# A change to a kernel

A Trainium2 kernel in raw Bass. Each change is traced through the code before it is run; then its result is given, and at the end why.

## The inputs

From the reference program:

~~~python
kernel_name = 'mk_adj_preln_d1_adj_512_30dd0a'
_drawn_inputs = setup_inputs
def setup_inputs(seed: int = 0):
    np.random.seed(seed)
    _w = jnp.asarray
    def _rec_inputs():
        import jax
        import jax.numpy as jnp
        _gk = jax.random.key(seed)
        x = -0.0002928 + 1 * jax.random.normal(jax.random.fold_in(_gk, 1), (16, 1024, 512), jnp.float32)
        _a = jax.random.bernoulli(jax.random.fold_in(_gk, 2), 0.03125, (1024, 1024))
        _af = _a.astype(jnp.float32)
        adj = _af
        return x, adj
    x, adj = _rec_inputs()
    def _L0_gnn_setup():
        import jax, jax.numpy as jnp
        import numpy as np
        B, N, D, H = (4, 2048, 512, 8)
        HD = D // H
        key = jax.random.key(seed)
        ks = jax.random.split(key, 10)
        x = jax.random.normal(ks[0], (B, N, D), dtype=jnp.float32)
        adj = (jax.random.uniform(ks[1], (N, N)) < 0.1).astype(jnp.float32)
        s = 1.0 / np.sqrt(D)
        Wq = jax.random.normal(ks[2], (D, D), dtype=jnp.float32) * s
        Wk = jax.random.normal(ks[3], (D, D), dtype=jnp.float32) * s
        Wv = jax.random.normal(ks[4], (D, D), dtype=jnp.float32) * s
        Wo = jax.random.normal(ks[5], (D, D), dtype=jnp.float32) * s
        bq = jnp.zeros((D,), jnp.float32)
        bk = jnp.zeros((D,), jnp.float32)
        bv = jnp.zeros((D,), jnp.float32)
        bo = jnp.zeros((D,), jnp.float32)
        return {'x': x, 'adj': adj, 'Wq': Wq, 'bq': bq, 'Wk': Wk, 'bk': bk, 'Wv': Wv, 'bv': bv, 'Wo': Wo, 'bo': bo}
    _L0_gnn_all = _L0_gnn_setup()
    _L0_gnn_in = {k: v for k, v in _L0_gnn_all.items() if k in ('Wq', 'bq', 'Wk', 'bk', 'Wv', 'bv', 'Wo', 'bo', )}
    del _L0_gnn_all
    return {
        "x": x,
        "adj": adj,
        "L0_gnn_Wq": _L0_gnn_in["Wq"],
        "L0_gnn_bq": _L0_gnn_in["bq"],
        "L0_gnn_Wk": _L0_gnn_in["Wk"],
        "L0_gnn_bk": _L0_gnn_in["bk"],
        "L0_gnn_Wv": _L0_gnn_in["Wv"],
        "L0_gnn_bv": _L0_gnn_in["bv"],
        "L0_gnn_Wo": _L0_gnn_in["Wo"],
        "L0_gnn_bo": _L0_gnn_in["bo"],
    }
def setup_inputs(seed=0):
    import zlib
    import numpy as np
    out = dict(_drawn_inputs(seed))
    spreads = {'L0_gnn_bq': (0.0, 0.8),
     'L0_gnn_bk': (0.0, 0.8),
     'L0_gnn_bv': (0.0, 0.1),
     'L0_gnn_bo': (0.0, 0.1)}
    factors = {}
    for name, (base, spread) in spreads.items():
        noise = np.random.default_rng([zlib.crc32(name.encode()), seed]).standard_normal(out[name].shape)
        drawn = base * np.exp(spread * noise) if base else spread * noise
        out[name] = jnp.asarray(drawn.astype(out[name].dtype))
    for name, factor in factors.items():
        out[name] = (out[name] * factor).astype(out[name].dtype)
    return out
~~~

## The kernel

This version passes the check below.

~~~python
from contextlib import ExitStack
import concourse.bass as bass
from concourse import mybir
ALU = mybir.AluOpType
ACT = mybir.ActivationFunctionType
F32 = mybir.dt.float32
F32R = mybir.dt.float32r
BF16 = mybir.dt.bfloat16
P = 128
EPS = 1e-5
NEG = 1e9
BIG = 2.0 ** 30
BANK = 512
MX_OF_STEP = [0, 2, 3, 3, 3, 3, 2, 0]
MROW_A_STEP, MROW_B_STEP = 5, 7
OUTS_OF_STEP = [[], [], [], [], [0], [1], [2], [3]]
PLACES = 3
SPLIT_STEPS = 6
class Shapes:
    def __init__(self, x, heads):
        self.B, self.N, self.D = x.shape
        self.H = heads
        self.HD = self.D // heads
        self.C = self.D // P
        self.T = self.N // P
        self.PAIRS = heads // 2
        self.HALVES = self.N // BANK
        assert self.HD == 64 and self.N == 1024 and self.D == BANK and self.PAIRS == self.C
def after(eng, sem, count):
    if isinstance(count, int) and count <= 0:
        return
    eng.wait_ge(sem, count)
def wait_apart(eng, sem, count, passed):
    eng.wait_ge(sem, count)
    eng.sem_inc(passed, 1)
def halves(n=2):
    return [(h, slice(h * BANK, (h + 1) * BANK)) for h in range(n)]
def project_stage(nc, sh, ctx_outer, io, scratch, keep):
    x, adj, Wq, bq, Wk, bk, Wv, bv, Wo, bo = io
    qk_d, v_d = scratch
    mask, maskT, Wo_hi, Wo_lo, bo_bc, ident, identb = keep
    B, C, T, PAIRS = sh.B, sh.C, sh.T, sh.PAIRS
    J = 2 * PAIRS
    with ExitStack() as ctx:
        def sb(name, shape, dt):
            return ctx.enter_context(nc.sbuf_tensor(name, shape, dt))
        def sem(name):
            return ctx.enter_context(nc.semaphore(name))
        W_hi = [sb(f"w{n}_hi", [P, C, sh.D], F32R) for n in "qkv"] + [Wo_hi]
        W_lo = [sb(f"w{n}_lo", [P, C, sh.D], F32R) for n in "qkv"] + [Wo_lo]
        xs = sb("xs", [P, T, sh.D], F32)
        adj_sb = sb("adj_sb", [P, 2, sh.N], F32)
        hT_hi = sb("hT_hi", [P, C, sh.N], F32R)
        hT_lo = sb("hT_lo", [P, C, sh.N], F32R)
        hi_out = sb("hi_out", [P, 2, sh.N], F32R)
        lo_out = sb("lo_out", [P, 2, sh.N], F32R)
        v_out = sb("v_out", [P, PAIRS, T, P], F32)
        bv_bc = sb("bv_bc", [P, sh.D], F32)
        bqk = sb("bqk", [P, PAIRS, 2], F32)
        stats = sb("stats", [P, T, 6], F32)
        mv = sb("mv", [P, T, 2], F32)
        ve = sb("ve", [P, T], F32)
        rv = sb("rv", [P, T], F32)
        y0 = sb("y0", [P, T], F32)
        t1 = sb("t1", [P, T], F32)
        t2 = sb("t2", [P, T], F32)
        t3 = sb("t3", [P, T], F32)
        rstd = sb("rstd", [P, T], F32)
        nmr = sb("nmr", [P, T], F32)
        tp = ctx.enter_context(nc.psum_tensor("tp", [P, 2, BANK], F32))
        qk_ps = ctx.enter_context(nc.psum_tensor("qk_ps", [P, 2, sh.N], F32))
        v_ps = ctx.enter_context(nc.psum_tensor("v_ps", [P, 2, BANK], F32))
        w_loaded = [sem(f"w_loaded{i}") for i in range(4)]
        bias_loaded = sem("bias_loaded")
        adj_loaded = [sem(f"adj_loaded{i}") for i in range(2)]
        x_loaded = sem("x_loaded")
        zeroed = sem("zeroed")
        ident_made = sem("ident_made")
        identb_made = sem("identb_made")
        bias_scaled = sem("bias_scaled")
        w_hi_made = sem("w_hi_made")
        w_lo_made = sem("w_lo_made")
        adj_turned = sem("adj_turned")
        maskT_made = sem("maskT_made")
        mask_made = sem("mask_made")
        ln_steps = sem("ln_steps")
        sqrt_made = sem("sqrt_made")
        stats_passed = sem("stats_passed")
        h_made = sem("h_made")
        h_turned = sem("h_turned")
        hT_hi_made = sem("hT_hi_made")
        hT_lo_made = sem("hT_lo_made")
        qk_ready = sem("qk_ready")
        qk_hi_made = sem("qk_hi_made")
        qk_lo_made = sem("qk_lo_made")
        v_ready = sem("v_ready")
        v_made = sem("v_made")
        qk_stored = [sem(f"qk_stored{i}") for i in range(2)]
        v_stored = sem("v_stored")
        v_flat = v_out[:, :, :, :].rearrange("p a t n -> p (a t n)").rearrange("p (w c n) -> p w c n", w=2, c=C)
        W_raw = [xs[:, 0:C, :], xs[:, C:2 * C, :], v_flat[:, 0], v_flat[:, 1]]
        W_scale = [1.0 / 8.0, 1.0, 1.0, 1.0]
        LN_OPS = 2 * T + 7
        block = ctx.enter_context(nc.Block())
        @block.sync
        def _(sp):
            for i, w in enumerate((Wq, Wk, Wv, Wo)):
                sp.dma_start(W_raw[i], w.rearrange("(c p) n -> p c n", p=P)).then_inc(w_loaded[i], 16)
            with nc.allow_non_contiguous_dma(reason="two vectors of 512, once"):
                sp.dma_start(bqk[:, :, 0], bq.rearrange("(c p) -> p c", p=P)).then_inc(bias_loaded, 16)
                sp.dma_start(bqk[:, :, 1], bk.rearrange("(c p) -> p c", p=P)).then_inc(bias_loaded, 16)
            sp.dma_start(bv_bc[:, :], bv.rearrange("(a n) -> a n", a=1).partition_broadcast(P)).then_inc(bias_loaded, 16)
            sp.dma_start(bo_bc[:, :], bo.rearrange("(a n) -> a n", a=1).partition_broadcast(P)).then_inc(bias_loaded, 16)
            for t in range(T):
                if t == 2:
                    sp.wait_ge(w_lo_made, 2)
                    sp.dma_start(xs[:, :, :], x[0].rearrange("(t p) n -> p t n", p=P)).then_inc(x_loaded, 16)
                after(sp, maskT_made, 2 * (t - 1))
                after(sp, mask_made, t - 1)
                sp.dma_start(adj_sb[:, t % 2, :], adj[t * P:(t + 1) * P, :]).then_inc(adj_loaded[t % 2], 16)
            def step(b, last):
                if not last:
                    sp.wait_ge(h_turned, b * T + T)
                    sp.dma_start(xs[:, :, :], x[b + 1].rearrange("(t p) n -> p t n", p=P)).then_inc(x_loaded, 16)
                for j in range(J):
                    sp.wait_ge(qk_hi_made, b * J + (j + 1))
                    sp.dma_start(qk_d[b, j // 2, 2 * (j % 2)], hi_out[:, j % 2, :].bitcast(F32)).then_inc(qk_stored[j % 2], 16)
                    sp.wait_ge(qk_lo_made, b * J + (j + 1))
                    sp.dma_start(qk_d[b, j // 2, 2 * (j % 2) + 1], lo_out[:, j % 2, :].bitcast(F32)).then_inc(qk_stored[j % 2], 16)
                sp.wait_ge(v_made, b * T + T)
                sp.dma_start(v_d[b].rearrange("a p n -> p a n"),
                             v_out[:, :, :, :].rearrange("p a t n -> p a (t n)")).then_inc(v_stored, 16)
            with sp.Fori(0, B - 1) as b:
                step(b, False)
            step(B - 1, True)
            for i in range(2):
                sp.wait_ge(qk_stored[i], 32 * (J // 2) * B)
            sp.wait_ge(v_stored, 16 * B)
        @block.gpsimd
        def _(pool):
            nc.gpsimd.memset(ident[:, :], 0.0).then_inc(zeroed, 1)
            pool.wait_ge(zeroed, 1)
            nc.gpsimd.affine_select(out=ident[:, :], in_=ident[:, :], compare_op=ALU.not_equal, fill=1.0, base=0,
                                    pattern=[[-1, P]], channel_multiplier=1).then_inc(ident_made, 1)
        @block.scalar
        def _(act):
            for i in range(4):
                act.wait_ge(w_loaded[i], 16)
                nc.scalar.mul(W_hi[i][:, :, :], W_raw[i], W_scale[i]).then_inc(w_hi_made, 1)
            def relu_ln(b):
                act.wait_ge(ln_steps, b * LN_OPS + 2 * T + 2)
                nc.scalar.activation(y0[:, :], rv[:, :], ACT.Sqrt).then_inc(sqrt_made, 1)
                act.wait_ge(ln_steps, b * LN_OPS + LN_OPS)
                for t in range(T):
                    nc.scalar.activation(xs[:, t, :], xs[:, t, :], ACT.Relu, bias=nmr[:, t:t + 1],
                                         scale=rstd[:, t:t + 1]).then_inc(h_made, 1)
            def step(b, last):
                for t in range(T):
                    act.wait_ge(h_turned, b * T + (t + 1))
                    nc.scalar.copy(hT_hi[:, :, t * P:(t + 1) * P],
                                   tp[:, t % 2, :].rearrange("p (c n) -> p c n", c=C)).then_inc(hT_hi_made, 1)
                for j in range(J):
                    act.wait_ge(qk_ready, b * J + (j + 1))
                    after(act, qk_stored[j % 2], b * (32 * (J // 2)) + 32 * (j // 2))
                    nc.scalar.activation(hi_out[:, j % 2, :], qk_ps[:, j % 2, :], ACT.Identity,
                                         bias=bqk[:, j // 2, j % 2:j % 2 + 1]).then_inc(qk_hi_made, 1)
                    if j == 3 and not last:
                        relu_ln(b + 1)
            act.wait_ge(bias_scaled, 1)
            relu_ln(0)
            first_then_loop(act, B, step)
        @block.vector
        def _(dve):
            for i in range(4):
                dve.wait_ge(w_hi_made, i + 1)
                nc.vector.scalar_tensor_tensor(out=W_lo[i][:, :, :].rearrange("p c n -> p (c n)"),
                                               in0=W_raw[i].rearrange("p c n -> p (c n)"), scalar=W_scale[i],
                                               in1=W_hi[i][:, :, :].bitcast(F32).rearrange("p c n -> p (c n)"),
                                               op0=ALU.mult, op1=ALU.subtract).then_inc(w_lo_made, 1)
            dve.wait_ge(bias_loaded, 64)
            nc.vector.tensor_scalar(bqk[:, :, 0], bqk[:, :, 0], W_scale[0], None, ALU.mult).then_inc(bias_scaled, 1)
            dve.wait_ge(ident_made, 1)
            nc.vector.tensor_copy(identb[:, :], ident[:, :]).then_inc(identb_made, 1)
            def layer_norm(b):
                at = b * LN_OPS
                dve.wait_ge(x_loaded, b * 16 + 16)
                for t in range(T):
                    nc.vector.bn_stats(stats[:, t, :], xs[:, t, :]).then_inc(ln_steps, 1)
                wait_apart(dve, ln_steps, at + T, stats_passed)
                for t in range(T):
                    nc.vector.bn_aggr(mv[:, t, :], stats[:, t, :]).then_inc(ln_steps, 1)
                dve.wait_ge(ln_steps, at + 2 * T)
                nc.vector.tensor_scalar(ve[:, :], mv[:, :, 1], EPS, None, ALU.add).then_inc(ln_steps, 1)
                dve.wait_ge(ln_steps, at + 2 * T + 1)
                nc.vector.reciprocal(rv[:, :], ve[:, :]).then_inc(ln_steps, 1)
                dve.wait_ge(sqrt_made, b + 1)
                nc.vector.tensor_tensor(t1[:, :], y0[:, :], y0[:, :], ALU.mult).then_inc(ln_steps, 1)
                dve.wait_ge(ln_steps, at + 2 * T + 3)
                nc.vector.tensor_tensor(t2[:, :], t1[:, :], ve[:, :], ALU.mult).then_inc(ln_steps, 1)
                dve.wait_ge(ln_steps, at + 2 * T + 4)
                nc.vector.tensor_scalar(t3[:, :], t2[:, :], -0.5, 1.5, ALU.mult, ALU.add).then_inc(ln_steps, 1)
                dve.wait_ge(ln_steps, at + 2 * T + 5)
                nc.vector.tensor_tensor(rstd[:, :], y0[:, :], t3[:, :], ALU.mult).then_inc(ln_steps, 1)
                dve.wait_ge(ln_steps, at + 2 * T + 6)
                nc.vector.scalar_tensor_tensor(out=nmr[:, :], in0=mv[:, :, 0], scalar=-1.0, in1=rstd[:, :],
                                               op0=ALU.mult, op1=ALU.mult).then_inc(ln_steps, 1)
            for t in range(T):
                for h in range(2):
                    dve.wait_ge(adj_turned, 2 * t + h + 1)
                    nc.vector.tensor_scalar(maskT[:, 4 * h:4 * h + 4, t * P:(t + 1) * P],
                                            v_ps[:, h, :].rearrange("p (k n) -> p k n", k=4), -1.0, None,
                                            ALU.add).then_inc(maskT_made, 1)
                nc.vector.tensor_scalar(mask[:, t, :], adj_sb[:, t % 2, :], -1.0, BIG, ALU.add,
                                        ALU.mult).then_inc(mask_made, 1)
                if t == 1:
                    layer_norm(0)
            def step(b, last):
                for t in range(T):
                    dve.wait_ge(hT_hi_made, b * T + (t + 1))
                    cols = slice(t * P, (t + 1) * P)
                    nc.vector.tensor_tensor(hT_lo[:, :, cols], tp[:, t % 2, :].rearrange("p (c n) -> p c n", c=C),
                                            hT_hi[:, :, cols].bitcast(F32), ALU.subtract).then_inc(hT_lo_made, 1)
                for j in range(J):
                    dve.wait_ge(qk_hi_made, b * J + (j + 1))
                    nc.vector.scalar_tensor_tensor(out=lo_out[:, j % 2, :], in0=qk_ps[:, j % 2, :],
                                                   scalar=bqk[:, j // 2, j % 2:j % 2 + 1],
                                                   in1=hi_out[:, j % 2, :].bitcast(F32), op0=ALU.add,
                                                   op1=ALU.subtract).then_inc(qk_lo_made, 1)
                    if j == 2 and not last:
                        layer_norm(b + 1)
                after(dve, v_stored, b * 16)
                for t in range(T):
                    dve.wait_ge(v_ready, b * T + (t + 1))
                    nc.vector.tensor_tensor(v_out[:, :, t, :], v_ps[:, t % 2, :].rearrange("p (a n) -> p a n", a=PAIRS),
                                            bv_bc[:, :].rearrange("p (a n) -> p a n", a=PAIRS),
                                            ALU.add).then_inc(v_made, 1)
            first_then_loop(dve, B, step)
        @block.tensor
        def _(pe):
            pe.wait_ge(ident_made, 1)
            for t in range(T):
                pe.wait_ge(adj_loaded[t % 2], 16 * (t // 2 + 1))
                for h in range(2):
                    after(pe, maskT_made, 2 * (t - 1) + h + 1)
                    for i in range(4):
                        kt = 4 * h + i
                        mm = pe.transpose(v_ps[:, h, i * P:(i + 1) * P], adj_sb[:, t % 2, kt * P:(kt + 1) * P], ident[:, :])
                    mm.then_inc(adj_turned, 1)
            pe.wait_ge(w_lo_made, 4)
            pe.wait_ge(maskT_made, 2 * T)
            def three_passes(out, lhs, rhs, n):
                for c in range(n):
                    for k, (l, r) in enumerate(((0, 0), (0, 1), (1, 0))):
                        mm = pe.matmul(out, lhs(l, c), rhs(r, c), start=(c == 0 and k == 0), stop=(c == n - 1 and k == 2))
                return mm
            hT = (hT_hi, hT_lo)
            def step(b, last):
                for t in range(T):
                    pe.wait_ge(h_made, b * T + (t + 1))
                    after(pe, hT_lo_made, b * T + (t - 1))
                    for c in range(C):
                        mm = pe.transpose(tp[:, t % 2, c * P:(c + 1) * P], xs[:, t, c * P:(c + 1) * P], ident[:, :])
                    mm.then_inc(h_turned, 1)
                for j in range(J):
                    w = (W_hi[j % 2], W_lo[j % 2])
                    after(pe, qk_lo_made, b * J + (j - 1))
                    for h, cols in halves():
                        if j == 0:
                            pe.wait_ge(hT_lo_made, b * T + 4 * (h + 1))
                        mm = three_passes(qk_ps[:, j % 2, cols],
                                          lambda l, c: w[l][:, c, (j // 2) * P:(j // 2 + 1) * P],
                                          lambda r, c: hT[r][:, c, cols], C)
                    mm.then_inc(qk_ready, 1)
                for t in range(T):
                    after(pe, v_made, b * T + (t - 1))
                    mm = three_passes(v_ps[:, t % 2, :], lambda l, c: hT[l][:, c, t * P:(t + 1) * P],
                                      lambda r, c: (W_hi[2], W_lo[2])[r][:, c, :], C)
                    mm.then_inc(v_ready, 1)
            first_then_loop(pe, B, step)
def first_then_loop(eng, count, step):
    step(0, False)
    with eng.Fori(1, count - 1) as b:
        step(b, False)
    step(count - 1, True)
def weave(base, more):
    out, done, seen = [], 0, 0
    slots = sum(item[0] in ("st", "mx", "w", "mrow") for item in base)
    for item in base:
        out.append(item)
        seen += item[0] in ("st", "mx", "w", "mrow")
        upto = len(more) * seen // slots
        out += more[done:upto]
        done = upto
    return out
def outs_of(units):
    items = []
    for u in units:
        items += [("bo", u)] + [("out", u, i, c) for i in (2 * u, 2 * u + 1) for c in range(4)]
        items += [("add", u), ("sty", u)] + ([("ldx", u + 2)] if u < 2 else [])
    return items
def slot_order(T, kind):
    j = 0
    if kind == "lead":
        items = [("load_v",), ("load",)]
        for hd in range(2):
            items += [("mx", j) for j in range(hd * T, hd * T + T)] + [("split", hd, i) for i in range(SPLIT_STEPS)]
        return items + [("mrow", 0), ("keep", 0), ("mrow", 1), ("keep", 1), ("rows_kept",)]
    if kind == "tail":
        return ([("ldx", 0), ("ldx", 1), ("w", 0, 0), ("w", 0, 1), ("copy_o",), ("sum",), ("ln",), ("exp_ln",), ("norm",),
                 ("high",), ("low",)] + outs_of(range(T // 2)) + [("stored",)])
    behind, ahead, outs = kind != "first", kind != "last", kind == "outs"
    items = [("ldx", 0), ("ldx", 1)] if outs else []
    split = []
    for s in range(T):
        pairs = [[("st", s, hd), ("exp", s, hd)] for hd in range(2)]
        acc = [("acc", s, hd) for hd in range(2)] if s else []
        w = [("w", s, h) for h in range(2)] if s or behind else []
        n_mx = MX_OF_STEP[s] if ahead else 0
        mx = [[("mx", j + i)] if i < n_mx else [] for i in range(4)]
        for i in range(4):
            if i < n_mx and (j + i) % T == T - 1:
                split = [("split", (j + i) // T, k) for k in range(SPLIT_STEPS)]
                if j + i == 2 * T - 1:
                    mx[i] += split
                    split = []
            elif i < n_mx and split:
                mx[i] += split[:2]
                split = split[2:]
        j += n_mx
        if s == 0 and behind:
            step = pairs[0] + pairs[1] + w + [("copy_o",)] + ([("load_v",)] if ahead else [])
        elif s == 0:
            step = pairs[0] + pairs[1] + [("load_v",)]
        elif s == 1 and behind:
            step = pairs[0] + pairs[1] + w[:1] + mx[0] + w[1:] + mx[1] + [("sum",), ("ln",), ("exp_ln",)] + acc
        elif s == 2 and behind:
            step = pairs[0] + mx[0] + pairs[1] + acc + mx[1] + w[:1] + mx[2] + w[1:] + mx[3]
        elif s == 3 and behind:
            step = pairs[0] + mx[0] + pairs[1] + [("norm",), ("high",), ("low",)] + acc + mx[1] + w[:1] + mx[2] + w[1:] + mx[3]
        elif s == MROW_B_STEP and ahead:
            step = (pairs[0][:1] + w[:1] + [("mrow", 1), ("keep", 1)] + pairs[0][1:] + pairs[1] + [("load",)] + w[1:] + acc)
        elif s == MROW_A_STEP and ahead:
            step = pairs[0] + mx[0] + pairs[1] + acc + mx[1] + w[:1] + [("mrow", 0), ("keep", 0)] + mx[2] + w[1:] + mx[3]
        else:
            step = pairs[0] + mx[0] + pairs[1] + acc + mx[1] + w[:1] + mx[2] + w[1:] + mx[3]
        if outs:
            step = weave(step, outs_of(OUTS_OF_STEP[s]))
        items += step
    if ahead:
        items.append(("rows_kept",))
    if outs:
        items.append(("stored",))
    return items
class Order:
    READ_BY = {"st": None, "mx": None, "mrow": "keep", "sum": "ln", "out": "add"}
    def __init__(self, T, kind):
        self.kind = kind
        self.items = slot_order(T, kind)
        self.count = [0] * PLACES
        self.unit = {}
        free_at = [i - PLACES for i in range(PLACES)]
        for at, item in enumerate(self.items):
            if item[0] not in self.READ_BY or self.key(item) in self.unit:
                continue
            place = min(range(PLACES), key=lambda i: free_at[i])
            assert free_at[place] < at
            self.unit[self.key(item)] = (place, self.count[place])
            self.count[place] += 1
            reader = self.READ_BY[item[0]]
            free_at[place] = at if reader is None else self.items.index((reader,) + self.key(item)[1:])
    @staticmethod
    def key(item):
        return ("out", item[1]) if item[0] in ("out", "add") else item
    def last_of(self, keys):
        last = {}
        for key in keys:
            place, number = self.unit[key]
            last[place] = number + 1
        return last
def attend_stage(nc, sh, io, scratch, keep, out):
    x = io[0]
    qk_d, v_d = scratch
    mask, maskT, Wo_hi, Wo_lo, bo_bc, _, identb = keep
    B, N, D, T, PAIRS, HD = sh.B, sh.N, sh.D, sh.T, sh.PAIRS, sh.HD
    HT = 2 * T
    OU = T // 2
    MROWS = 3
    KB_ROWS = HD + MROWS
    ADDS = 2 * (T - 1)
    NS = B * PAIRS
    with ExitStack() as ctx:
        def sb(name, shape, dt):
            return ctx.enter_context(nc.sbuf_tensor(name, shape, dt))
        def sem(name):
            return ctx.enter_context(nc.semaphore(name))
        k_hl = sb("k_hl", [P, 2, 2, N], F32R)
        q_hh = sb("q_hh", [P, 2, 2, N], F32R)
        k_h1 = sb("k_h1", [P, 2, 2, N], F32R)
        q_lm = sb("q_lm", [P, 2, 2, N], F32R)
        v_sb = sb("v_sb", [P, 2, T, P], F32)
        probs = sb("probs", [P, 2, 2, N], F32)
        acc = sb("acc", [P, 2, 2, N], F32)
        o_sb = sb("o_sb", [P, N], F32)
        rsum = sb("rsum", [P, N], F32)
        oT_hi = sb("oT_hi", [P, PAIRS, N], F32R)
        oT_lo = sb("oT_lo", [P, PAIRS, N], F32R)
        xy = sb("xy", [P, 2, 2, D], F32)
        ones = sb("ones", [P, HD], F32)
        qmax = sb("qmax", [P, 2, T], F32)
        empty = sb("empty", [P, 2, T], F32)
        rest = sb("rest", [P, 2, T], F32)
        pieces = sb("pieces", [P, 2, T, KB_ROWS + 1], BF16)
        place_ps = [ctx.enter_context(nc.psum_tensor(f"place_ps{i}", [P, N], F32)) for i in range(PLACES)]
        o_ps = ctx.enter_context(nc.psum_tensor("o_ps", [P, N], F32))
        ready = [sem(f"ready{i}") for i in range(PLACES)]
        read = [sem(f"read{i}") for i in range(PLACES)]
        qk_loaded = [[sem(f"qk_loaded{i}{hd}") for hd in range(2)] for i in range(2)]
        qk2_loaded = [sem(f"qk2_loaded{i}") for i in range(2)]
        v_loaded = [sem(f"v_loaded{i}") for i in range(2)]
        x_loaded = [sem(f"x2_loaded{i}") for i in range(2)]
        y_stored = [sem(f"y_stored{i}") for i in range(2)]
        consts = sem("consts")
        q_lm_zeroed = sem("q_lm_zeroed")
        mx_passed = sem("mx_passed")
        sp_passed = sem("sp_passed")
        m_steps = sem("m_steps")
        exp_done = sem("exp_done")
        pv_done = sem("pv_done")
        o_copied = sem("o_copied")
        added = sem("added")
        recip_ready = sem("recip_ready")
        o_normed = sem("o_normed")
        oT_hi_made = sem("oT_hi_made")
        oT_lo_made = sem("oT_lo_made")
        xbo_made = sem("xbo_made")
        block = ctx.enter_context(nc.Block())
        orders = {kind: Order(T, kind) for kind in ("lead", "first", "plain", "outs", "last", "tail")}
        ALONE = {-1: "lead", 0: "first", NS - 1: "last", NS: "tail"}
        class Slot:
            def __init__(self, n, p, half, b):
                self.n, self.p, self.half, self.b = n, p, half, b
                self.par, self.nxt = p % 2, (p + 1) % 2
                is_int = isinstance(n, int)
                self.kind = ALONE.get(n, None) if is_int else None
                self.kind = self.kind or ("outs" if p == 0 else "plain")
                self.order = orders[self.kind]
                if is_int:
                    before = [ALONE.get(m) or ("outs" if m % PAIRS == 0 else "plain") for m in range(-1, n)]
                    self.before = [sum(orders[k].count[i] for k in before) for i in range(PLACES)]
                else:
                    before = ["lead", "first"] + ["plain"] * ((p or PAIRS) - 1)
                    body = ["plain"] * (PAIRS - 1) + ["outs"]
                    self.before = [b * sum(orders[k].count[i] for k in body) + sum(orders[k].count[i] for k in before)
                                   for i in range(PLACES)]
            def place(self, item):
                return self.order.unit[Order.key(item)][0]
            def count(self, item):
                place, number = self.order.unit[Order.key(item)]
                return self.before[place] + (number + 1)
            def wait_free(self, eng, item):
                place, number = self.order.unit[Order.key(item)]
                if self.kind != "lead" or number:
                    eng.wait_ge(read[place], self.before[place] + number)
            def wait_made(self, eng, item):
                eng.wait_ge(ready[self.place(item)], self.count(item))
            def wait_read(self, eng, item):
                eng.wait_ge(read[self.place(item)], self.count(item))
        def every_slot(eng, slot):
            slot(Slot(-1, PAIRS - 1, -1, 0))
            slot(Slot(0, 0, 0, 0))
            with eng.Fori(0, B - 1) as b:
                for i in range(1, PAIRS + 1):
                    slot(Slot(b * PAIRS + i, i % PAIRS, b * 2 + i // 2, b))
            for n in range(NS - 3, NS + 1):
                slot(Slot(n, n % PAIRS, n // 2, B - 1))
        @block.sync
        def _(sp):
            def load_qk(b, pair, par):
                QHI, QLO, KHI, KLO = range(4)
                lo, hi = slice(0, HD), slice(HD, P)
                for hd in range(2):
                    for dst, rows, i in ((q_hh, lo, QHI), (k_hl, lo, KHI), (q_hh, hi, QHI), (k_hl, hi, KLO)):
                        sp.dma_start(dst[rows, par, hd].bitcast(F32),
                                     qk_d[b, pair, i, hd * HD:(hd + 1) * HD]).then_inc(qk_loaded[par][hd], 16)
                for dst, i in ((k_h1, KHI), (q_lm, QLO)):
                    sp.dma_start(dst[lo, par].bitcast(F32),
                                 qk_d[b, pair, i].rearrange("(h p) n -> p h n", h=2)).then_inc(qk2_loaded[par], 16)
            def rows_of(a, b, u):
                return a[b, 2 * u * P:2 * (u + 1) * P, :].rearrange("(t p) n -> p t n", p=P)
            load_qk(0, 0, 0)
            def slot(s):
                n, p, b, order = s.n, s.p, s.b, s.order
                for item in order.items:
                    if item[0] == "load" and not (isinstance(n, int) and n + 2 >= NS):
                        for place, number in order.last_of(k for k in order.unit if k[0] == "st").items():
                            wait_apart(sp, ready[place], s.before[place] + number, sp_passed)
                        load_qk(batch_of(n, p, b, 2), (p + 2) % PAIRS, s.par)
                    if item[0] == "load_v":
                        if s.kind not in ("lead", "first"):
                            wait_apart(sp, pv_done, n * T, sp_passed)
                        sp.dma_start(v_sb[:, s.nxt].rearrange("p t n -> p (t n)"),
                                     v_d[batch_of(n, p, b, 1), (p + 1) % PAIRS]).then_inc(v_loaded[s.nxt], 16)
                    if item[0] == "ldx":
                        u = item[1]
                        if u >= 2:
                            wait_apart(sp, y_stored[u % 2], b * (16 * OU // 2) + 16 * (u // 2), sp_passed)
                        sp.dma_start(xy[:, u % 2], rows_of(x, b, u)).then_inc(x_loaded[u % 2], 16)
                    if item[0] == "sty":
                        wait_apart(sp, read[s.place(("out", item[1]))], s.count(("out", item[1])), sp_passed)
                        sp.dma_start(rows_of(out, b, item[1]), xy[:, item[1] % 2]).then_inc(y_stored[item[1] % 2], 16)
                    if item[0] == "stored":
                        for i in range(2):
                            wait_apart(sp, y_stored[i], (b + 1) * (16 * OU // 2), sp_passed)
            def batch_of(n, p, b, more):
                if isinstance(n, int):
                    return (n + more) // PAIRS
                return b + ((p or PAIRS) + more) // PAIRS
            every_slot(sp, slot)
        @block.gpsimd
        def _(pool):
            nc.gpsimd.memset(pieces[:, :, :, :], 0.0).then_inc(consts, 1)
            nc.gpsimd.memset(ones[:, :], 1.0).then_inc(consts, 1)
            pool.wait_ge(consts, 2)
            nc.gpsimd.memset(k_h1[HD:P, :, :, :].bitcast(F32), 1.0).then_inc(consts, 1)
            nc.gpsimd.memset(q_lm[HD:P, :, :, :].bitcast(F32), 0.0).then_inc(q_lm_zeroed, 1)
            pool.wait_ge(q_lm_zeroed, 1)
            def accumulate(s, t, hd):
                pool.wait_ge(exp_done, s.n * HT + (2 * t + hd + 1))
                if t == 1:
                    before = probs[:, 0, hd, :]
                else:
                    pool.wait_ge(added, s.n * ADDS + (2 * (t - 2) + hd + 1))
                    before = acc[:, s.par, hd, :]
                nc.gpsimd.tensor_tensor(acc[:, s.par, hd, :], before, probs[:, t % 2, hd, :], ALU.add).then_inc(added, 1)
            def low_part(n, pair):
                pool.wait_ge(oT_hi_made, n + 1)
                nc.gpsimd.tensor_tensor(oT_lo[:, pair, :], o_sb[:, :], oT_hi[:, pair, :].bitcast(F32),
                                        ALU.subtract).then_inc(oT_lo_made, 1)
            def add_bo(b, u):
                pool.wait_ge(x_loaded[u % 2], b * (16 * OU // 2) + 16 * (u // 2 + 1))
                for i in range(2):
                    nc.gpsimd.tensor_tensor(xy[:, u % 2, i, :], xy[:, u % 2, i, :], bo_bc[:, :], ALU.add).then_inc(xbo_made, 1)
            def slot(s):
                for item in s.order.items:
                    if item[0] == "acc":
                        accumulate(s, item[1], item[2])
                    if item[0] == "low":
                        low_part(s.n - 1, (s.p - 1) % PAIRS)
                    if item[0] == "bo":
                        add_bo(s.b, item[1])
            every_slot(pool, slot)
        @block.scalar
        def _(act):
            def keep_mrows(s, hd):
                s.wait_made(act, ("mrow", hd))
                place = s.place(("mrow", hd))
                nc.scalar.copy(q_lm[HD:KB_ROWS, s.nxt, hd, :], place_ps[place][HD:KB_ROWS, :]).then_inc(read[place], 1)
            def slot(s):
                n = s.n
                for item in s.order.items:
                    if item[0] == "exp":
                        _, t, hd = item
                        s.wait_read(act, ("st", t, hd))
                        pr = probs[:, t % 2, hd, :]
                        nc.scalar.activation(pr, pr, ACT.Exp).then_inc(exp_done, 1)
                    if item[0] == "copy_o":
                        act.wait_ge(pv_done, n * T)
                        nc.scalar.copy(o_sb[:, :], o_ps[:, :]).then_inc(o_copied, 1)
                    if item[0] == "ln":
                        s.wait_made(act, ("sum",))
                        place = s.place(("sum",))
                        nc.scalar.activation(rsum[:, :], place_ps[place][:, :], ACT.Ln).then_inc(read[place], 1)
                    if item[0] == "exp_ln":
                        s.wait_read(act, ("sum",))
                        nc.scalar.activation(rsum[:, :], rsum[:, :], ACT.Exp, scale=-1.0).then_inc(recip_ready, 1)
                    if item[0] == "high":
                        act.wait_ge(o_normed, n)
                        nc.scalar.copy(oT_hi[:, (s.p - 1) % PAIRS, :], o_sb[:, :]).then_inc(oT_hi_made, 1)
                    if item[0] == "keep":
                        keep_mrows(s, item[1])
            act.wait_ge(q_lm_zeroed, 1)
            every_slot(act, slot)
        @block.vector
        def _(dve):
            def mask_scores(s, t, hd):
                s.wait_made(dve, ("st", t, hd))
                after(dve, pv_done, s.n * T + (t - 1))
                last = max(t - 2, 1) if t >= 2 else T + t - 2
                after(dve, added, s.n * ADDS + (2 * (last - 1) + hd + 1 - (ADDS if t < 2 else 0)))
                place = s.place(("st", t, hd))
                nc.vector.scalar_tensor_tensor(out=probs[:, t % 2, hd, :], in0=maskT[:, t, :], scalar=NEG,
                                               in1=place_ps[place][:, :], op0=ALU.mult, op1=ALU.add).then_inc(read[place], 1)
            def take_max(s, j):
                place = s.place(("mx", j))
                wait_apart(dve, ready[place], s.count(("mx", j)), mx_passed)
                ps = place_ps[place][:, :]
                nc.vector.tensor_tensor_reduce(ps, ps, mask[:, j % T, :], 1.0, -3.0e38, ALU.add, ALU.max,
                                               qmax[:, j // T, j % T:j % T + 1]).then_inc(read[place], 1)
            def split_max(s, hd, i):
                piece = [pieces[:, hd, :, HD + i] for i in range(MROWS)]
                q, e, r = qmax[:, hd, :], empty[:, hd, :], rest[:, hd, :]
                if i == 0:
                    for place, number in s.order.last_of([("mx", j) for j in range(hd * T, hd * T + T)]).items():
                        dve.wait_ge(read[place], s.before[place] + number)
                    op = nc.vector.tensor_scalar(e, q, -BIG / 2, BIG - NEG, ALU.is_lt, ALU.mult)
                else:
                    dve.wait_ge(m_steps, (s.n + 1) * (2 * SPLIT_STEPS) + (SPLIT_STEPS * hd + i))
                if i == 1:
                    op = nc.vector.tensor_tensor(q, q, e, ALU.add)
                if i == 2:
                    op = nc.vector.tensor_scalar(piece[0], q, -1.0, None, ALU.mult)
                if i == 3:
                    op = nc.vector.scalar_tensor_tensor(out=r, in0=q, scalar=-1.0, in1=piece[0], op0=ALU.mult, op1=ALU.subtract)
                if i == 4:
                    op = nc.vector.tensor_copy(piece[1], r)
                if i == 5:
                    op = nc.vector.tensor_tensor(piece[2], r, piece[1], ALU.subtract)
                op.then_inc(m_steps, 1)
            def norm(n):
                dve.wait_ge(recip_ready, n + 1)
                nc.vector.tensor_tensor(o_sb[:, :], o_sb[:, :], rsum[:, :], ALU.mult).then_inc(o_normed, 1)
            def add_out(s, u):
                s.wait_made(dve, ("out", u))
                dve.wait_ge(xbo_made, s.b * T + (2 * u + 2))
                place = s.place(("out", u))
                tiles = xy[:, u % 2].rearrange("p t n -> p (t n)")
                nc.vector.tensor_tensor(tiles, place_ps[place][:, :], tiles, ALU.add).then_inc(read[place], 1)
            def slot(s):
                for item in s.order.items:
                    if item[0] == "st":
                        mask_scores(s, item[1], item[2])
                    if item[0] == "mx":
                        take_max(s, item[1])
                    if item[0] == "split":
                        split_max(s, item[1], item[2])
                    if item[0] == "norm":
                        norm(s.n - 1)
                    if item[0] == "add":
                        add_out(s, item[1])
            dve.wait_ge(consts, 1)
            every_slot(dve, slot)
        @block.tensor
        def _(pe):
            def query_scores(s, j):
                hd, qt = j // T, j % T
                if qt == 0:
                    pe.wait_ge(qk_loaded[s.nxt][hd], (s.half + s.par + 1) * 64)
                s.wait_free(pe, ("mx", j))
                place = s.place(("mx", j))
                for h, cols in halves():
                    mm = pe.matmul(place_ps[place][:, cols], q_hh[:, s.nxt, hd, qt * P:(qt + 1) * P],
                                   k_hl[:, s.nxt, hd, cols], start=True, stop=True)
                mm.then_inc(ready[place], 1)
            def max_rows(s, hd):
                s.wait_free(pe, ("mrow", hd))
                pe.wait_ge(m_steps, (s.n + 1) * (2 * SPLIT_STEPS) + SPLIT_STEPS * (hd + 1))
                place = s.place(("mrow", hd))
                for qt in range(T):
                    mm = pe.matmul(place_ps[place][0:KB_ROWS, qt * P:(qt + 1) * P], pieces[:, hd, qt, 0:KB_ROWS],
                                   identb[:, :], start=True, stop=True)
                mm.then_inc(ready[place], 1)
            def key_scores(s, t, hd):
                par = s.par
                if t == 0 and hd == 0:
                    pe.wait_ge(qk2_loaded[par], (s.half + 1) * 32)
                s.wait_free(pe, ("st", t, hd))
                keys = slice(t * P, (t + 1) * P)
                place = s.place(("st", t, hd))
                for h, cols in halves():
                    pe.matmul(place_ps[place][:, cols], k_hl[:, par, hd, keys], q_hh[:, par, hd, cols], start=True, stop=False)
                for h, cols in halves():
                    mm = pe.matmul(place_ps[place][:, cols], k_h1[:, par, hd, keys], q_lm[:, par, hd, cols],
                                   start=False, stop=True)
                mm.then_inc(ready[place], 1)
            def weigh(n, t, h, par, loads):
                if t == 0 and h == 0:
                    pe.wait_ge(v_loaded[par], loads * 16)
                    after(pe, o_copied, n)
                if h == 0:
                    pe.wait_ge(exp_done, n * HT + (2 * t + 2))
                cols = slice(h * BANK, (h + 1) * BANK)
                for hd in range(2):
                    rows = slice(hd * HD, (hd + 1) * HD)
                    mm = pe.matmul(o_ps[rows, cols], v_sb[:, par, t, rows], probs[:, t % 2, hd, cols],
                                   start=(t == 0), stop=(t == T - 1))
                if h == 1:
                    mm.then_inc(pv_done, 1)
            def sums(s):
                s.wait_free(pe, ("sum",))
                pe.wait_ge(added, s.n * ADDS)
                place = s.place(("sum",))
                for h, cols in halves():
                    for hd in range(2):
                        rows = slice(hd * HD, (hd + 1) * HD)
                        mm = pe.matmul(place_ps[place][rows, cols], ones[:, :], acc[:, s.nxt, hd, cols], start=True, stop=True)
                mm.then_inc(ready[place], 1)
            def project_out(s, u, i, c):
                toks = slice(i * P, (i + 1) * P)
                place = s.place(("out", u))
                if i == 0 and c == 0:
                    pe.wait_ge(oT_lo_made, s.b * PAIRS + PAIRS)
                if i == 2 * u and c == 0:
                    s.wait_free(pe, ("out", u))
                for k, (l, r) in enumerate(((oT_hi, Wo_hi), (oT_hi, Wo_lo), (oT_lo, Wo_hi))):
                    mm = pe.matmul(place_ps[place][:, (i % 2) * BANK:(i % 2 + 1) * BANK], l[:, c, toks], r[:, c, :],
                                   start=(c == 0 and k == 0), stop=(c == PAIRS - 1 and k == 2))
                if i == 2 * u + 1 and c == PAIRS - 1:
                    mm.then_inc(ready[place], 1)
            def slot(s):
                for item in s.order.items:
                    if item[0] == "st":
                        key_scores(s, item[1], item[2])
                    if item[0] == "mx":
                        query_scores(s, item[1])
                    if item[0] == "w":
                        _, t, h = item
                        if t == 0:
                            weigh(s.n - 1, T - 1, h, s.nxt, s.half + s.par)
                        else:
                            weigh(s.n, t - 1, h, s.par, s.half + 1)
                    if item[0] == "sum":
                        sums(s)
                    if item[0] == "mrow":
                        max_rows(s, item[1])
                    if item[0] == "rows_kept":
                        for hd in range(2):
                            s.wait_read(pe, ("mrow", hd))
                    if item[0] == "out":
                        project_out(s, item[1], item[2], item[3])
            pe.wait_ge(consts, 3)
            every_slot(pe, slot)
def graph_attention_kernel(nc, x, adj, Wq, bq, Wk, bk, Wv, bv, Wo, bo, out):
    sh = Shapes(x, heads=8)
    with ExitStack() as ctx:
        def sb(name, shape, dt):
            return ctx.enter_context(nc.sbuf_tensor(name, shape, dt))
        keep = (
            sb("mask", [P, sh.T, sh.N], BF16),
            sb("maskT", [P, sh.T, sh.N], BF16),
            sb("Wo_hi", [P, sh.C, sh.D], F32R),
            sb("Wo_lo", [P, sh.C, sh.D], F32R),
            sb("bo_bc", [P, sh.D], F32),
            sb("ident", [P, P], F32),
            sb("identb", [P, P], BF16),
        )
        qk_d = nc.dram_tensor("qk_scratch", [sh.B, sh.PAIRS, 4, P, sh.N], F32).ap()
        v_d = nc.dram_tensor("v_scratch", [sh.B, sh.PAIRS, P, sh.T * P], F32).ap()
        io = (x, adj, Wq, bq, Wk, bk, Wv, bv, Wo, bo)
        project_stage(nc, sh, ctx, io, (qk_d, v_d), keep)
        attend_stage(nc, sh, io, (qk_d, v_d), keep, out)
_INS = ["x", "adj"] + [f"L0_gnn_{n}" for n in ("Wq", "bq", "Wk", "bk", "Wv", "bv", "Wo", "bo")]
def kernel(**inputs):
    import numpy as _np
    import concourse.bacc as _bacc
    from concourse import mybir as _mybir
    from concourse.bass_utils import run_bass_kernel_spmd as _run
    nc = _bacc.Bacc("TRN2", target_bir_lowering=False, num_devices=1)
    arrays, args = {}, []
    for name in _INS:
        a = _np.ascontiguousarray(inputs[name])
        arrays[f"in_{name}"] = a
        args.append(nc.dram_tensor(f"in_{name}", a.shape, _mybir.dt.from_np(a.dtype), kind="ExternalInput").ap())
    out = nc.dram_tensor("out_0", arrays["in_x"].shape, _mybir.dt.float32, kind="ExternalOutput").ap()
    graph_attention_kernel(nc, *args, out)
    r = _run(nc, [arrays], core_ids=[0])
    return r.results[0]["out_0"]
~~~

## The check

Each version is built for the chip and then run in the instruction-level simulator with its race detector on. The run must end, and the outputs must be finite and agree with the reference within bounds. A version can fail by a data race, a semaphore race, a deadlock, NaN or inf, wrong values, a read of memory that it has not written, or a refusal by the build. The simulator fills memory that was never written with NaN and refuses most reads of bytes that still belong to an earlier tile.

## Change 1, to the kernel above

~~~diff
--- before.py
+++ after.py
@@ -11,9 +11,10 @@
 NEG = 1e9
 BIG = 2.0 ** 30
 BANK = 512
-MX_OF_STEP = [0, 2, 3, 3, 3, 3, 2, 0]
-MROW_A_STEP, MROW_B_STEP = 5, 7
-OUTS_OF_STEP = [[], [], [], [], [0], [1], [2], [3]]
+MX_OF_STEP = {False: [0, 2, 3, 3, 3, 3, 2, 0],
+              True: [0, 0, 1, 2, 4, 4, 5, 0]}
+MROW_STEP = 7
+SUM_STEP = {False: 2, True: 1}
 PLACES = 3
 SPLIT_STEPS = 6
 class Shapes:
@@ -310,42 +311,39 @@
                  ("high",), ("low",)] + outs_of(range(T // 2)) + [("stored",)])
     behind, ahead, outs = kind != "first", kind != "last", kind == "outs"
     items = [("ldx", 0), ("ldx", 1)] if outs else []
+    beside = []
     split = []
     for s in range(T):
         pairs = [[("st", s, hd), ("exp", s, hd)] for hd in range(2)]
         acc = [("acc", s, hd) for hd in range(2)] if s else []
         w = [("w", s, h) for h in range(2)] if s or behind else []
-        n_mx = MX_OF_STEP[s] if ahead else 0
-        mx = [[("mx", j + i)] if i < n_mx else [] for i in range(4)]
-        for i in range(4):
-            if i < n_mx and (j + i) % T == T - 1:
-                split = [("split", (j + i) // T, k) for k in range(SPLIT_STEPS)]
-                if j + i == 2 * T - 1:
-                    mx[i] += split
-                    split = []
-            elif i < n_mx and split:
-                mx[i] += split[:2]
-                split = split[2:]
+        n_mx = MX_OF_STEP[outs][s] if ahead else 0
+        mx = [[("mx", j + i)] if i < n_mx else [] for i in range(max(n_mx, 4))]
+        for i in range(n_mx):
+            if split:
+                mx[i] += split.pop(0)
+            if j + i == T - 1:
+                split = [[("split", 0, k) for k in ks] for ks in ((0, 1), (2, 3), (4, 5))] + [[("mrow", 0), ("keep", 0)]]
+            if j + i == 2 * T - 1:
+                mx[i] += [("split", 1, k) for k in range(SPLIT_STEPS)]
         j += n_mx
-        if s == 0 and behind:
-            step = pairs[0] + pairs[1] + w + [("copy_o",)] + ([("load_v",)] if ahead else [])
-        elif s == 0:
-            step = pairs[0] + pairs[1] + [("load_v",)]
-        elif s == 1 and behind:
-            step = pairs[0] + pairs[1] + w[:1] + mx[0] + w[1:] + mx[1] + [("sum",), ("ln",), ("exp_ln",)] + acc
-        elif s == 2 and behind:
-            step = pairs[0] + mx[0] + pairs[1] + acc + mx[1] + w[:1] + mx[2] + w[1:] + mx[3]
-        elif s == 3 and behind:
-            step = pairs[0] + mx[0] + pairs[1] + [("norm",), ("high",), ("low",)] + acc + mx[1] + w[:1] + mx[2] + w[1:] + mx[3]
-        elif s == MROW_B_STEP and ahead:
-            step = (pairs[0][:1] + w[:1] + [("mrow", 1), ("keep", 1)] + pairs[0][1:] + pairs[1] + [("load",)] + w[1:] + acc)
-        elif s == MROW_A_STEP and ahead:
-            step = pairs[0] + mx[0] + pairs[1] + acc + mx[1] + w[:1] + [("mrow", 0), ("keep", 0)] + mx[2] + w[1:] + mx[3]
+        if s == MROW_STEP and ahead:
+            step = pairs[0][:1] + w[:1] + [("mrow", 1), ("keep", 1)] + pairs[0][1:] + pairs[1] + [("load",)] + w[1:] + acc
         else:
-            step = pairs[0] + mx[0] + pairs[1] + acc + mx[1] + w[:1] + mx[2] + w[1:] + mx[3]
-        if outs:
-            step = weave(step, outs_of(OUTS_OF_STEP[s]))
-        items += step
+            step = pairs[0] + mx[0] + pairs[1]
+            if behind and s == SUM_STEP[outs] + 1:
+                step += [("norm",), ("high",), ("low",)]
+            step += acc + mx[1] + w[:1] + mx[2] + w[1:] + sum(mx[3:], [])
+        if s == 0:
+            step += ([("copy_o",)] if behind else []) + ([("load_v",)] if ahead else [])
+        if behind and s == SUM_STEP[outs]:
+            step += [("sum",), ("ln",), ("exp_ln",)]
+        if outs and s >= SUM_STEP[outs] + 2:
+            beside += step
+        else:
+            items += step
+    if outs:
+        items += weave(beside, outs_of(range(T // 2)))
     if ahead:
         items.append(("rows_kept",))
     if outs:
~~~

### Trace

1. Diff, in order.
 - `MX_OF_STEP` becomes two tables, `False` [0,2,3,3,3,3,2,0] and `True` [0,0,1,2,4,4,5,0]. `MROW_A_STEP` and `OUTS_OF_STEP` go, and `MROW_STEP` = 7 stands for the old B step.
 - `SUM_STEP` places `sum`/`ln`/`exp_ln`. These touch `acc`, `rsum`, a place of two PSUM banks, `added` and `recip_ready`.
 - `beside` is added. `split` becomes a list of chunks, with `("mrow",0)`,`("keep",0)` as the fourth chunk (`pieces`, `q_lm`, `m_steps`).
 - The per-step branches, except the one for `MROW_STEP`, collapse into one form. `acc` now precedes `w` in step 1, and `norm`/`high`/`low` come one step after the sum.
 - In `outs` slots, steps 3 to 7 are gathered and woven with all four output units (`xy`, `oT_*`, `place_ps`, `xbo_made`, `y_stored`).
 No tensor, shape or engine body changes.

2. Are all 16 `mx` items emitted once? `False`: 0+2+3+3+3+3+2 = 16. `True`: 1+2+4+4+5 = 16. Step 6 of `outs` has n_mx = 5, so `mx` has five lists. The step takes mx[0], mx[1], mx[2] and `sum(mx[3:], [])`, which covers the fifth. With n_mx below 4, `range(max(n_mx, 4))` leaves empty lists, so indexing is safe. `sum` is still the Python builtin, and no removed name is used elsewhere.

3. Splits, plain slot. `mx 7` falls in step 3 and sets four chunks after its own pop test. `mx 8`, `9`, `10` in step 4 carry (0,1), (2,3), (4,5), and `mx 11` in step 5 carries mrow 0 and keep 0. In `outs`, `mx 7..10` are step 5, and `mx 11` with the mrow is in step 6. `mx 15` is in step 6 in both and appends all six steps of split 1, and mrow 1 follows in step 7. All chunks are consumed.

4. Can mrow 0 read unfinished `pieces`? PE waits `m_steps` >= (n+1)*12 + 6. Slot 0 needs 18: 12 come from the lead and 6 from split 0. Split step 5 is attached to `mx 10`, before `mx 11`, so DVE reaches it without needing the mrow. Each split with i > 0 waits on `m_steps`, and split 0 waits on the `read` counts of its eight `mx`. Value and order are both covered.

5. Does `keep 0` overwrite rows still in use? It writes `q_lm[HD:KB_ROWS, s.nxt, 0]`, last read by the previous slot's key scores. ACT has by then run exps of the current slot, each after `read[place]` from DVE, after `ready[place]` from later PE matmuls. The Trainium skill's TensorE page says matmuls complete in program order, so those reads are finished. The next reader is slot n+1's `st`, and `rows_kept` makes PE wait for both mrow reads first.

6. Place allocation. A place is recycled in `Order` only when its reader's index lies before the new item. Across slots, `wait_free` uses `read[place] >= before + number`, and `before` sums `orders[k].count` from the new orders, so the changed counts follow. Check the loop formula at b=1, p=1: lead + first + one body of 3 plain and 1 outs, which are slots -1 through 4 ahead of slot 5. Right. At p=0, lead + first + 3 plain precede slot 4 at b=0. Right.

7. Does one `out` holding a place starve the rest? Unit u+1 begins after `add u`, so one output is held at a time. A woven item may fall between mrow and keep, and a new `out` could start there: mrow one place, out another, the third free. The assertion `free_at[place] < at` holds. `sum` is in step 1 of `outs`, before any output.

8. Weave numbers. `beside` has 10 st, 10 w, 15 mx and 2 mrow = 37 slots. `more` is 12+12+11+11 = 46 items. At seen = 37, upto = 46, so everything is emitted, followed by `rows_kept` and `stored`. The four output matmul groups per bank run inside their own place, c = 0..3 in order for i = 2u and then 2u+1. Interleaved `st`, `mx` and `w` matmuls use other banks, so no `start` clears an open group.

9. Are outputs read before the last pair is ready? `low` of slot 4 is in step 2 (SUM_STEP 1 plus 1) and the first `out` is in step 3. PE waits `oT_lo_made` >= 0*4+4 = 4, which slot 4's `low_part` supplies as the fourth. `low_part` itself waits `oT_hi_made`, closing the high half too.

10. Output ring. `ldx 2` waits `y_stored[0]` at b*32+16 after `sty 0`. `bo 2` waits `x_loaded[0]` at b*32+32. `add u` waits `xbo_made` at b*8+2u+2. Each depends on an earlier item in the list, so SP and Pool stalls resolve.

11. `sum` later in a plain slot. It reads `acc[:, s.nxt]` after `added >= s.n*ADDS`, while this slot's `acc 1`, `acc 2` write `acc[:, s.par]`. The half it reads is rewritten by `acc 1` of slot n+1, gated by `exp_done` of that slot, which sits behind PE work later than the sum. Disjoint now and ordered later.

12. `o_sb` and `rsum`. `norm` waits `recip_ready` n, made by ACT after `copy_o`. `high` waits `o_normed` n. Next slot's `copy_o` must follow `low`: Pool runs `low`, then an `acc` that DVE waits for through `added` at t=4 or t=5, then exp, PE `w`, and `pv_done` (n+1)*T. Next `ln` on `rsum` is behind ACT's own `o_normed` wait.

13. Step 1 reorder: does `acc 1` before `w` leave a hole over `probs`? `st 2` needs `pv_done` n*8+1, from step 1's w, and `added` from `acc 1`. Both stay in step 1, ahead of step 2. `st 4` waits `acc 2`. `weigh(n,0)` waits `o_copied` n, from step 0. The waits keep their producers earlier.

14. DMA reloads. `load` stays after both `st 7` items and waits the last `ready` of each place used by `st`. The halves it overwrites are not those the current `mx` items read, which use `s.nxt`. `load_v` stays after step 0's w and waits `pv_done` n*T.

15. Cycle search: every cross-engine wait examined points to an earlier item of one shared list, so no cycle was found. Increments of `read[place]` from DVE and ACT are serialized by PE's `wait_free`. The riskiest new access is mrow 0 straight after `mx 11`, reading `pieces`. It is closed by `pe.wait_ge(m_steps, ...)`, and its result by `rows_kept`. The forecast is a pass.

Verdict before the run: it passes the check (chance of passing: 90 in 100).

### Result

The version passed the check.

## Why change 1 passed

A near version deadlocked:

~~~text
DeadlockException: Deadlock detected!
simulate(): machine quiescent with 22 timeline(s) still parked — deadlock:
  Core 0: PE waits for DVE, DVE waits for PE.
  The program has branches, so an instruction said to be still to come may never run.
  Core 0: PE is stuck at I-6715 (Matmult, kernel.py:661): m_steps (Sem154) is 62 and must be >= 66. DVE I-3907 (TensorScal
~~~

From that version to this one:

~~~diff
--- before.py
+++ after.py
@@ -14,5 +14,5 @@
 MX_OF_STEP = {False: [0, 2, 3, 3, 3, 3, 2, 0],
               True: [0, 0, 1, 2, 4, 4, 5, 0]}
-MROW_A_STEP, MROW_B_STEP = 5, 7
+MROW_STEP = 7
 SUM_STEP = {False: 2, True: 1}
 PLACES = 3
@@ -321,16 +321,12 @@
         mx = [[("mx", j + i)] if i < n_mx else [] for i in range(max(n_mx, 4))]
         for i in range(n_mx):
-            if (j + i) % T == T - 1:
-                split = [("split", (j + i) // T, k) for k in range(SPLIT_STEPS)]
-                if j + i == 2 * T - 1:
-                    mx[i] += split
-                    split = []
-            elif split:
-                mx[i] += split[:2]
-                split = split[2:]
+            if split:
+                mx[i] += split.pop(0)
+            if j + i == T - 1:
+                split = [[("split", 0, k) for k in ks] for ks in ((0, 1), (2, 3), (4, 5))] + [[("mrow", 0), ("keep", 0)]]
+            if j + i == 2 * T - 1:
+                mx[i] += [("split", 1, k) for k in range(SPLIT_STEPS)]
         j += n_mx
-        if s == MROW_A_STEP and ahead:
-            mx[1] += [("mrow", 0), ("keep", 0)]
-        if s == MROW_B_STEP and ahead:
+        if s == MROW_STEP and ahead:
             step = pairs[0][:1] + w[:1] + [("mrow", 1), ("keep", 1)] + pairs[0][1:] + pairs[1] + [("load",)] + w[1:] + acc
         else:
~~~

The easiest place to break is the position of `("mrow", 0)` in an `outs` slot. There `mx` 7, 8, 9 and 10 all fall in step 5. The new code queues `((0, 1), (2, 3), (4, 5))` and then `[[("mrow", 0), ("keep", 0)]]`, one chunk per later `mx`, through `mx[i] += split.pop(0)`. The three split chunks therefore ride on `mx` 8, 9 and 10, and the row product on `mx` 11, whatever the step table says.

The near version pinned it with `if s == MROW_A_STEP and ahead: mx[1] += [("mrow", 0), ("keep", 0)]`, where `MROW_A_STEP` is 5. In an `outs` slot `mx[1]` is `mx` 8, which carries only split steps 0 and 1. PE waits for `(s.n + 1) * (2 * SPLIT_STEPS) + SPLIT_STEPS * (hd + 1)`. For slot 4, the first `outs` slot, that is 60 + 6 = 66, and the message shows 62 = 60 + 2. The other four split steps stand on DVE's list behind `take_max` of `mx` 9 and 10, and PE issues those only after `mrow 0`. The message confirms that each engine waits for the other. The exact DVE wait is cut off, but it is likely the one on `ready` for `mx` 9.

The rule comes from the code: each engine walks one shared list in order, so a producer must not be listed behind items of its own engine that wait for work held back by its waiter.

On a chip. No chip run of this version is shown, and a pass in the simulator leaves that open.

The trace in hindsight. The forecast was right. Steps 3 and 4 decided it: in `outs`, `mx` 7 to 10 in step 5 and `mx` 11 in step 6, with split step 5 attached to `mx` 10 before the row product. Recounting gives the same 16 `mx` items, 37 slots, 46 woven items, 18 for slot 0 and six slots ahead of slot 5. Step 15 names the `m_steps` wait as what closes the riskiest access. That wait protects the data, while the list order found in step 4 prevents the deadlock. The pass settles the cycle search of step 15, which claimed only the waits examined, and the doubts over place recycling in step 7, for the simulator run.

To carry over. When work in a shared per-engine item list is moved between steps, recount for every slot kind which producer items come before each wait. An item pinned to a fixed step can overtake its producers once a second table shifts them.
